# A change to a kernel

A Trainium2 kernel in raw Bass. Each change is traced through the code before it is run; then its result is given, and at the end why.

## The inputs

The reference program's inputs, by name, type and shape:

~~~text
x: float32 [4096, 128]
adj: int32 [4096, 4096]
L0_gnn_Wq: float32 [128, 128]
L0_gnn_Wk: float32 [128, 128]
L0_ffn_Wg: float32 [128, 8]
L0_ffn_bg: float32 [8]
L0_ffn_bias: float32 [8]
L0_ffn_W1: float32 [8, 128, 256]
L0_ffn_b1: float32 [8, 256]
L0_ffn_W2: float32 [8, 256, 128]
L0_ffn_b2: float32 [8, 128]
~~~

## The kernel

This version passes the check below. Parts that the changes do not touch are left out, as marked.

~~~python
from contextlib import ExitStack
import concourse.bass as bass
from concourse import mybir
F32 = mybir.dt.float32
F16 = mybir.dt.float16
BF16 = mybir.dt.bfloat16
I32 = mybir.dt.int32
ALU = mybir.AluOpType
ACT = mybir.ActivationFunctionType
AX_X = mybir.AxisListType.X
P = 128
SUB = 4
PAIR = 2
AHEAD = 4
# ... lines 15 to 17 left out
W_SCALE = 64.0
# ... lines 19 to 22 left out
def gnn_moe_layer(nc, x, adj, Wq, Wk, Wg, bg, bias, W1, b1, W2, b2, out):
    N, D = x.shape
    E_N, _, F = W1.shape
    T = N // P
    CH = SUB * P
    C = N // CH
    SW = PAIR * P
    S = N // SW
    QS = 4
    QW = QS * SW
    NQ = N // QW
    FB = F // P
    B = E_N * FB
# ... lines 36 to 41 stand in the diff
        def sb(name, shape, dt):
            return ctx.enter_context(nc.sbuf_tensor(name, shape, dt))
        def ps(name, shape, dt):
            return ctx.enter_context(nc.psum_tensor(name, shape, dt))
        def sem(name):
            return ctx.enter_context(nc.semaphore(name))
        base = sb("base", [P, T, D], F32)
        xn = sb("xn", [P, T, D], F32)
        xa = sb("xa", [P, T, D + 1], F16)
        xl = sb("xl", [P, T, D], BF16)
        kqh = sb("kqh", [P, 2, N], F16)
        kql = sb("kql", [P, 2, N], BF16)
        adj_in = sb("adj_in", [P, 2, SUB, QW], I32)
        noedge = sb("noedge", [P, RING, SUB, SW], BF16)
        e_f = sb("e_f", [P, 2, PAIR * CH], F32)
        e_h = sb("e_h", [P, 2, PAIR * CH], F16)
        e_l = sb("e_l", [P, 2, PAIR * CH], BF16)
        w1h = sb("w1h", [P, E_N * F], F16)
        w1l = sb("w1l", [P, E_N * F], BF16)
# ... lines 61 to 67 stand in the diff
        wg = sb("wg", [P, E_N], F32)
        wgh = sb("wgh", [P, E_N], F16)
        wgl = sb("wgl", [P, E_N], BF16)
# ... lines 71 to 79 stand in the diff
        ident_h = sb("ident_h", [P, P], F16)
        ident_b = sb("ident_b", [P, P], BF16)
        mask_i = sb("mask_i", [P, P], BF16)
# ... lines 83 to 85 left out
        mv = sb("mv", [P, T, 2], F32)
        veps = sb("veps", [P, T], F32)
        rstd = sb("rstd", [P, T], F32)
        xc = sb("xc", [P, 2, SUB, D], F32)
        xth = sb("xth", [P, 2, CH], F16)
        xtl = sb("xtl", [P, 2, CH], BF16)
        ss = sb("ss", [P, 2, SUB * 2], F32)
        rn = sb("rn", [P, 2, SUB * 2], F32)
        den = sb("den", [P, 2, SUB], F32)
# ... lines 95 to 101 left out
        kn, kch, kcl = e_f, e_h, e_l
        sq = noedge[:, AHEAD:].rearrange("p (u r) s j -> p u (r s j)", u=2).bitcast(F32)
        h_f = w1_in[:, 0:2 * CH].rearrange("p (u n) -> p u n", u=2)
        h_h = w1_in[:, 2 * CH:3 * CH].bitcast(F16).rearrange("p (u n) -> p u n", u=2)
        h_l = w1_in[:, 3 * CH:4 * CH].bitcast(BF16).rearrange("p (u n) -> p u n", u=2)
        x2h, x2l = kqh[:, 0, :], kql[:, 0, :]
        ps_s = ps("ps_s", [P, 2, PAIR * CH], F32)
        ps_o = ps("ps_o", [P, SUB, 2 * P], F32)
        ps_z = ps("ps_z", [P, CH], F32)
        ps_y = ps("ps_y", [P, SUB, D], F32)
        kq_rows = [ps_s[:, 0, :], ps_o[:].rearrange("p s d -> p (s d)")]
        y_of = [ps_y[:], ps_o[:, 0:2, :].rearrange("p s (h d) -> p (s h) d", d=D)]
        x_in = [sem(f"x_in{i}") for i in range(4)]
        w_in = sem("w_in")
        wff_in = sem("wff_in")
        adj_s = [sem("adj_in0"), sem("adj_in1")]
        b2_moved = sem("b2_moved")
        out_s = sem("out_s")
        k_set = sem("k_set")
        k_ok = sem("k_ok")
# ... lines 122 to 127 stand in the diff
        xc_ok = sem("xc_ok")
        xa_ok = sem("xa_ok")
        xn_ok = sem("xn_ok")
        xl_ok = sem("xl_ok")
        xt_ps = sem("xt_ps")
        xth_ok = sem("xth_ok")
        xtl_ok = sem("xtl_ok")
        kq_ps = sem("kq_ps")
        sq_ok = sem("sq_ok")
        ss_ok = sem("ss_ok")
        rn_ok = sem("rn_ok")
        kn_ok = sem("kn_ok")
        kch_ok = sem("kch_ok")
        kcl_ok = sem("kcl_ok")
        kt_ps = sem("kt_ps")
        kth_ok = sem("kth_ok")
        ktl_ok = sem("ktl_ok")
        conv = sem("conv")
        s_ps = sem("s_ps")
        e_ok = sem("e_ok")
        eh_ok = sem("eh_ok")
        el_ok = sem("el_ok")
        pv = sem("pv")
# ... lines 151 to 157 left out
        g_ps = sem("g_ps")
        g_rd = sem("g_rd")
# ... lines 160 to 165 stand in the diff
        y_ps = sem("y_ps")
        done = sem("done")
# ... lines 168 to 173 stand in the diff
            for n in range(lo, 1):
                turn(n, n % 2)
            with eng.Fori(1, C - 4, 2) as n1:
                for k in range(2):
                    turn(n1 + k, 1 - k)
            for n in range(C - 3, C + 1):
                turn(n, n % 2)
# ... lines 181 to 187 left out
        def _(sp):
            for i in range(4):
                n = T // 4
                sp.dma_start(base[:, i * n:(i + 1) * n, :],
                             x.rearrange("(i t p) d -> i p t d", i=4, p=P)[i]).then_inc(x_in[i], 16)
# ... lines 193 to 199 stand in the diff
                load_adj(0, q)
            with sp.Fori(1, C) as c:
                for q in range(NQ):
                    sp.wait_ge(conv, c * S + QS * (q - 1))
                    load_adj(c, q)
            with sp.Fori(0, C) as c:
                sp.wait_ge(done, c + 1)
                sp.dma_start(out.rearrange("(c s p) d -> c p s d", s=SUB, p=P)[c],
                             base[:, bass.ds(c * SUB, SUB), :]).then_inc(out_s, 16)
            sp.wait_ge(out_s, 16 * C)
        @block.gpsimd
        def _(pool):
# ... lines 212 to 218 stand in the diff
                                        pattern=[[-1, P]], channel_multiplier=1).then_inc(k_ok, 1)
            nc.gpsimd.affine_select(out=least[:], in_=least[:], compare_op=ALU.is_ge, fill=0.0, base=0,
                                    pattern=[[-1, E_N], [1, E_N]], channel_multiplier=0).then_inc(k_ok, 1)
            for i in range(4):
                pool.wait_ge(st_ok, i + 1)
                r = slice(i * T // 4, (i + 1) * T // 4)
                nc.gpsimd.tensor_tensor(rstd[:, r], veps[:, r], half[:, r], ALU.pow).then_inc(rs_ok, 1)
            def turn(n, u):
                if exists(n + 2):
                    pool.wait_ge(xa_ok, n + 3)
                    t = bass.ds((n + 2) * SUB, SUB)
                    nc.gpsimd.tensor_tensor(xl[:, t, :], xc[:, u], xa[:, t, 0:D], ALU.subtract).then_inc(xl_ok, 1)
# ... lines 231 to 237 stand in the diff
        @block.scalar
        def _(act):
# ... lines 240 to 296 stand in the diff
            def gate(c):
                act.wait_ge(g_d, c + 1)
                A.activation(pe_[:], lg[:], ACT.Exp).then_inc(g_e, 1)
# ... lines 300 to 336 stand in the diff
            pe.wait_ge(k_ok, 5)
            pe.wait_ge(w_in, 7 * 16)
            for k in range(2):
# ... lines 340 to 374 stand in the diff
                pe.wait_ge(conv, n + 1)
                p = n & (S - 1)
                ch = bass.ds(((n >> (S.bit_length() - 1)) & (C - 1)) * CH, CH)
                for b in range(PAIR):
                    o = ps_s[:, u, b * CH:(b + 1) * CH]
                    j = bass.ds(p * SW + b * P, P)
                    for s in range(SUB):
                        M.matmul(o[:, s * P:(s + 1) * P],
# ... lines 383 to 386 left out
                    mm = M.matmul(o, kql[:, 1, j], kqh[:, 0, ch], start=False, stop=True, skip_group_check=True)
                mm.then_inc(s_ps, 1)
            def attend(n, p, u):
                pe.wait_ge(el_ok, n + 1)
                for b in range(PAIR):
                    j = p * PAIR + b
                    for s in range(SUB):
                        w = slice(b * CH + s * P, b * CH + (s + 1) * P)
                        M.matmul(ps_o[:, s, 0:D + 1], e_h[:, u, w], tile(xa, j), start=False, stop=False,
                                 skip_group_check=True)
                        M.matmul(ps_o[:, s, 0:D], e_h[:, u, w], tile(xl, j), start=False, stop=False,
                                 skip_group_check=True)
# ... lines 399 to 421 stand in the diff
                pe.wait_ge(l2_x, c + 1)
                for s in range(SUB):
                    mm = M.transpose(ps_z[:, s * P:(s + 1) * P], xc[:, 0, s, :], ident[:])
                mm.then_inc(t_ps, 1)
            def gate(c):
                pe.wait_ge(t_l, c + 1)
                for s in range(SUB):
                    o = ps_z[:, s * E_N:(s + 1) * E_N]
                    i = bass.ds(c * CH + s * P, P)
                    M.matmul(o, x2h[:, i], wgh[:], start=True, stop=False)
                    M.matmul(o, x2h[:, i], wgl[:], start=False, stop=False)
                    mm = M.matmul(o, x2l[:, i], wgh[:], start=False, stop=True)
                mm.then_inc(g_ps, 1)
            def clear():
# ... lines 436 to 441 stand in the diff
                if not ffn:
                    def turn(p0, first=False):
                        for k in range(QS):
                            n = c * S + p0 + k
                            pe.wait_ge(e_ok, n + 1)
                            scores(n + 2, k % 2)
                            if first and k == 0:
                                if c > 0:
                                    pe.wait_ge(o_free, c)
                                clear()
                            attend(n, p0 + k, k % 2)
                    turn(0, first=True)
                    for lo, hi, prepare in ((QS, MID, transposes), (MID, LATE, gate), (LATE, S, None)):
                        with pe.Fori(lo, hi - QS + 1, QS) as p0:
                            turn(p0)
# ... lines 457 to 459 left out
                for p in range(S):
                    u, n, m = p % 2, c * S + p, (c - LAG) * B + p
                    if p == MID:
# ... lines 463 to 469 stand in the diff
                    if p == 0:
                        pe.wait_ge(o_free, c)
                        clear()
                    elif p == MID - 1:
                        pe.wait_ge(h_ok, m + 1)
                        transposes(c - 1)
# ... lines 476 to 518 stand in the diff
            q_rows = T // 4
            def stats(i):
                dve.wait_ge(x_in[i], 16)
                for t in range(i * q_rows, (i + 1) * q_rows):
                    V.bn_stats(st[:, t, :], base[:, t, :])
                dve.drain()
                for t in range(i * q_rows, (i + 1) * q_rows):
                    V.bn_aggr(mv[:, t, :], st[:, t, :])
                dve.drain()
                r = slice(i * q_rows, (i + 1) * q_rows)
                V.tensor_scalar(veps[:, r], mv[:, r, 1], LN_EPS, None, ALU.add).then_inc(st_ok, 1)
            def turn(n, u):
                if exists(n):
                    dve.wait_ge(rn_ok, n + 1)
                    V.scalar_tensor_tensor(kn[:, u].rearrange("p (a d) -> p a d", d=D),
# ... lines 534 to 581 stand in the diff
            def low(n, u):
                dve.wait_ge(eh_ok, n + 1)
                V.tensor_tensor(e_l[:, u], e_f[:, u], e_h[:, u], ALU.subtract).then_inc(el_ok, 1)
            def hidden(m, u):
                dve.wait_ge(hh_ok, m + 1)
                V.tensor_tensor(h_l[:, u], h_f[:, u], h_h[:, u], ALU.subtract).then_inc(hl_ok, 1)
            def gather(m, c, e, y=ps_y):
                dve.wait_ge(y_ps, m + 1)
                for s in range(SUB):
                    V.scalar_tensor_tensor(tile(base, c * SUB + s), y[:, s, :],
                                           cw[:, bass.ds(c & 1, 1), s, bass.ds(e, 1)].rearrange("p a e -> p (a e)"),
                                           tile(base, c * SUB + s), ALU.mult, ALU.add)
                dve.drain()
# ... lines 595 to 614 stand in the diff
                                           ALU.mult, ALU.add)
                dve.drain()
            def second_stats(c):
                for s in range(SUB):
                    V.bn_stats(st[:, s, :], tile(base, c * SUB + s))
                dve.drain()
                for s in range(SUB):
                    V.bn_aggr(mv[:, s, :], st[:, s, :])
                dve.drain()
                V.tensor_scalar(veps[:, 0:SUB], mv[:, 0:SUB, 1], LN_EPS, None, ALU.add).then_inc(l2_st, 1)
            def normalise(c):
                dve.wait_ge(l2_rs, c + 1)
                for s in range(SUB):
                    V.tensor_scalar(xc[:, 0, s, :], tile(base, c * SUB + s), mv[:, s, 0:1], rstd[:, s:s + 1],
                                    ALU.subtract, ALU.mult)
                dve.drain().then_inc(l2_x, 1)
            def transposed(c):
                dve.wait_ge(t_h, c + 1)
                ch = bass.ds(c * CH, CH)
                V.tensor_tensor(x2l[:, ch], ps_z[:], x2h[:, ch], ALU.subtract).then_inc(t_l, 1)
            def read_gate(c):
                dve.wait_ge(g_ps, c + 1)
                V.scalar_tensor_tensor(lg[:], ps_z[:, 0:SUB * E_N].rearrange("p (s e) -> p s e", e=E_N),
                                       1.0 / W_SCALE, gb[:, 0:1, :].broadcast_to([P, SUB, E_N]),
                                       ALU.mult, ALU.add).then_inc(g_rd, 1)
                dve.drain()
            def rank_gate(c):
                V.tensor_tensor(lg[:], lg[:], gb[:, 1:2, :].broadcast_to([P, SUB, E_N]), ALU.add)
                dve.drain()
                for s in range(SUB):
                    V.tensor_tensor(diff[:, s], lg[:, s:s + 1, :].broadcast_to([P, E_N, E_N]),
                                    lg[:, s, :].unsqueeze(2).broadcast_to([P, E_N, E_N]), ALU.subtract)
                V.tensor_reduce(top[:, 0], lg[:], AX_X, ALU.max)
                dve.drain()
                for s in range(SUB):
                    V.tensor_tensor(diff[:, s], diff[:, s], least[:], ALU.is_ge)
                V.tensor_tensor(lg[:], lg[:], top[:, 0].unsqueeze(2).broadcast_to([P, SUB, E_N]),
                                ALU.subtract).then_inc(g_d, 1)
                dve.drain()
                V.tensor_reduce(rank[:], diff[:], AX_X, ALU.add)
                dve.drain()
            def weigh(c):
                dve.wait_ge(g_e, c + 1)
                V.scalar_tensor_tensor(rank[:], rank[:], 2.0, pe_[:], ALU.is_lt, ALU.mult)
                dve.drain()
                V.tensor_reduce(top[:, 0], rank[:], AX_X, ALU.add)
                dve.drain()
                V.reciprocal(top[:, 1], top[:, 0])
                dve.drain()
# ... lines 664 to 666 left out
                dve.drain()
# ... lines 668 to 672 left out
            def b2_part(i):
                if i == 0:
                    V.tensor_scalar(b2_in[:, 0, :], b2_in[:, 0, :], W_SCALE, None, ALU.mult)
                    dve.drain()
                V.tensor_copy(b2_s[:, i, :], b2_in[:, i, :]).then_inc(b2_ok, 1)
                if i < 2:
# ... lines 679 to 684 stand in the diff
                    u, n, m = p % 2, c * S + p, (c - LAG) * B + p
                    q, k = p // QS + 1, p % QS
                    if ffn:
                        hidden(m, u)
                    if prep and p == MID - 1:
                        transposed(c - 1)
                    if prep and p == LATE - 1:
# ... lines 692 to 696 left out
                    if not (last and p == S - 1):
                        if prep or p > 0:
                            dve.wait_ge(pv, n)
                        low(n + 1, 1 - u)
                    if p == S - 1:
                        finish(c)
                    if ffn and u == 1:
# ... lines 704 to 754 stand in the diff
def kernel(**inputs):
    import numpy as _np
# ... lines 757 to 772 left out
~~~

## The check

Each version is built for the chip and then run in the instruction-level simulator with its race detector on. The run must end, and the outputs must be finite and agree with the reference within bounds. A version can fail by a data race, a semaphore race, a deadlock, NaN or inf, wrong values, a read of memory that it has not written, or a refusal by the build. The simulator fills memory that was never written with NaN and refuses most reads of bytes that still belong to an earlier tile. The race detector takes semaphore waits and drains, with what follows from them, as order. Queue order serves between TensorE's matmuls and transposes, except in the row-tile case below; on another engine it does not order a compute instruction's write after an earlier compute instruction's read, whatever the distance. It also counts as data races, when nothing orders them, two engines on one PSUM bank and 32-partition quadrant, reads included; two matmuls from different row tiles of one tiling mode into one bank and quadrant; and two Pool instructions in which different Q7 cores both read or both write the same 16 partitions, the cores being counted from each operand's start partition. A wait on an engine's compute instruction covers its earlier compute instructions. Most reads of SBUF or PSUM bytes last written under another tensor's name are refused, padding included.

## Change 1, to the kernel above

~~~diff
--- before.py
+++ after.py
@@ -36,6 +36,7 @@
     LAG = 2
     MID, LATE = S // 2, 3 * S // 4
     PREP = 4
+    PIECES = 8
     SC = 1.0 / (UNIT_SCALE * UNIT_SCALE)
     assert B == S and D == P and FB == PAIR
     with ExitStack() as ctx:
@@ -61,7 +62,7 @@
         w2h = sb("w2h", [P, B * D], F16)
         w2l = sb("w2l", [P, B * D], BF16)
         w1_in = sb("w1_in", [P, E_N * F], F32)
-        w2_in = adj_in[:, 1, 0:2, :].bitcast(F32).rearrange("p s n -> p (s n)")
+        w2_in = sb("w2_in", [P, B * D], F32)
         wkq_in = sb("wkq_in", [P, 2, D], F32)
         wkqh = sb("wkqh", [P, 2 * D], F16)
         wkql = sb("wkql", [P, 2 * D], BF16)
@@ -71,9 +72,9 @@
         gb = sb("gb", [P, 2, E_N], F32)
         b1_in = sb("b1_in", [B, P], F32)
         b1c = sb("b1c", [P, B], F32)
-        b2_in = sb("b2_in", [1, 3, E_N * D], F32)
-        b2_s = sb("b2_s", [1, 3, E_N * D], BF16)
-        b2_p = sb("b2_p", [3, E_N * D], BF16)
+        b2_in = sb("b2_in", [E_N, 3, D], F32)
+        b2_s = sb("b2_s", [E_N, 3, D], BF16)
+        b2_p = sb("b2_p", [3, E_N, D], BF16)
         ones3 = sb("ones3", [3, P], BF16)
         zero1 = sb("zero1", [1, 2 * D], F16)
         ident = sb("ident", [P, P], F32)
@@ -122,6 +123,7 @@
         wt_ps = sem("wt_ps")
         w_h = sem("w_h")
         w_l = sem("w_l")
+        wff_h = sem("wff_h")
         b2_ok = sem("b2_ok")
         st_ok = sem("st_ok")
         rs_ok = sem("rs_ok")
@@ -160,6 +162,7 @@
         g_d = sem("g_d")
         g_e = sem("g_e")
         z_ps = sem("z_ps")
+        left_z = sem("left_z")
         h_ok = sem("h_ok")
         hh_ok = sem("hh_ok")
         hl_ok = sem("hl_ok")
@@ -168,6 +171,10 @@
         block = ctx.enter_context(nc.Block())
         def tile(m, t):
             return m[:, bass.ds(t, 1), :].rearrange("p a d -> p (a d)")
+        def piece(i, parts):
+            k, n = divmod(i, PIECES // 2)
+            w = E_N * F // (PIECES // 2)
+            return parts[k], (w1_in, w2_in)[k], slice(n * w, (n + 1) * w)
         def exists(n):
             return not isinstance(n, int) or 0 <= n < C
         def turns(eng, lo, turn):
@@ -193,7 +200,7 @@
             rows = adj.rearrange("(c s p) (q w) -> c q p s w", s=SUB, p=P, w=QW)
             def load_adj(c, q):
                 sp.dma_start(adj_in[:, q % 2], rows[c, q]).then_inc(adj_s[q % 2], 16)
-            sp.wait_ge(w_l, 3)
+            sp.wait_ge(wff_in, 32)
             for q in range(NQ):
                 if q >= 2:
                     sp.wait_ge(conv, QS * (q - 1))
@@ -212,7 +219,7 @@
             for m, v in ((ident, 0.0), (ident_h, 0.0), (ident_b, 0.0), (mask_i, 0.0), (half, -0.5),
                          (least, LEAST), (ones3, 1.0), (zero1, 0.0)):
                 nc.gpsimd.memset(m[:], v).then_inc(k_set, 1)
-            nc.gpsimd.memset(xa[:, :, D:D + 1], 1.0).then_inc(k_set, 1)
+            nc.gpsimd.memset(xa[:, :, D:D + 1], 2.0).then_inc(k_set, 1)
             pool.wait_ge(k_set, 9)
             for m, v in ((ident, 1.0), (ident_h, 1.0), (ident_b, 1.0), (mask_i, MASK)):
                 nc.gpsimd.affine_select(out=m[:], in_=m[:], compare_op=ALU.not_equal, fill=v, base=0,
@@ -231,7 +238,10 @@
                 if exists(n + 1):
                     pool.wait_ge(ss_ok, n + 2)
                     nc.gpsimd.tensor_tensor(rn[:, 1 - u], ss[:, 1 - u], half[:, 0:2 * SUB], ALU.pow).then_inc(rn_ok, 1)
-            turns(pool, -2, turn)
+                if exists(n):
+                    pool.wait_ge(kch_ok, n + 1)
+                    nc.gpsimd.tensor_tensor(kcl[:, u], kn[:, u], kch[:, u], ALU.subtract).then_inc(kcl_ok, 1)
+            turns(pool, -3, turn)
             with pool.Fori(0, C) as c:
                 pool.wait_ge(l2_st, c + 1)
                 nc.gpsimd.tensor_tensor(rstd[:, 0:SUB], veps[:, 0:SUB], half[:, 0:SUB], ALU.pow).then_inc(l2_rs, 1)
@@ -240,57 +250,56 @@
             A = nc.scalar
             for dst, src in ((wkq_in[:, 0, :], Wk), (wkq_in[:, 1, :], Wq),
                              (b1_in[:], b1.rearrange("e (b f) -> (e b) f", f=P)), (wg[:], Wg),
-                             (b2_in[:, 0, :], b2.rearrange("(a e) d -> a (e d)", a=1)),
+                             (b2_in[:, 0, :], b2),
                              (gb[:, 0, :], bg.rearrange("(a e) -> a e", a=1).broadcast_to([P, E_N])),
                              (gb[:, 1, :], bias.rearrange("(a e) -> a e", a=1).broadcast_to([P, E_N]))):
                 act.dma_start(dst, src).then_inc(w_in, 16)
             act.dma_start(w1_in[:].rearrange("p (e f) -> p e f", e=E_N),
                           W1.rearrange("e d f -> d e f")).then_inc(wff_in, 16)
-            act.dma_start(w2_in.rearrange("p (g d) -> p g d", d=D),
+            act.dma_start(w2_in[:].rearrange("p (g d) -> p g d", d=D),
                           W2.rearrange("e (b f) d -> f (e b) d", f=P)).then_inc(wff_in, 16)
             act.wait_ge(wt_ps, 1)
             A.activation(wkqh[:], ps_y[:, 0:2, :].rearrange("p a d -> p (a d)"), ACT.Copy, scale=W_SCALE).then_inc(w_h, 1)
             A.activation(b1c[:], ps_y[:, 2, 0:B], ACT.Copy)
             A.activation(wgh[:], wg[:], ACT.Copy, scale=W_SCALE).then_inc(w_h, 1)
             def turn(n, u):
+                if exists(n):
+                    act.wait_ge(kn_ok, n + 1)
+                    if exists(n - 2):
+                        act.wait_ge(kt_ps, n - 1)
+                    A.activation(kch[:, u], kn[:, u], ACT.Copy).then_inc(kch_ok, 1)
                 if exists(n - 1):
                     act.wait_ge(kt_ps, n)
                     A.activation(kqh[:, :, bass.ds((n - 1) * CH, CH)],
                                  ps_s[:, 1, 0:CH].bitcast(F16).rearrange("p (k i) -> p k i", k=2),
                                  ACT.Copy).then_inc(kth_ok, 1)
-                if exists(n):
-                    act.wait_ge(kn_ok, n + 1)
-                    A.activation(kch[:, u], kn[:, u], ACT.Copy).then_inc(kch_ok, 1)
-                if exists(n + 1):
-                    act.wait_ge(kq_ps, n + 2)
-                    A.activation(sq[:, 1 - u], kq_rows[1 - u], ACT.Square).then_inc(sq_ok, 1)
                 if exists(n + 2):
-                    t = bass.ds((n + 2) * SUB, SUB)
-                    act.wait_ge(xc_ok, n + 3)
-                    A.activation(xa[:, t, 0:D], xc[:, u], ACT.Copy).then_inc(xa_ok, 1)
-                    act.wait_ge(xt_ps, n + 3)
-                    A.activation(xth[:, u], ps_z[:], ACT.Copy).then_inc(xth_ok, 1)
-                    A.activation(xn[:, t, :], xc[:, u], ACT.Copy).then_inc(xn_ok, 1)
-            turn(-2, 0)
-            turn(-1, 1)
-            act.wait_ge(wff_in, 32)
-            A.activation(w2h[:], w2_in, ACT.Copy, scale=W_SCALE).then_inc(w_h, 1)
-            A.activation(w1h[:], w1_in[:], ACT.Copy, scale=W_SCALE).then_inc(w_h, 1)
-            turns(act, 0, turn)
-            def exps(n, u):
+                    act.wait_ge(kq_ps, n + 3)
+                    A.activation(sq[:, u], kq_rows[u], ACT.Square).then_inc(sq_ok, 1)
+                if exists(n + 3):
+                    t = bass.ds((n + 3) * SUB, SUB)
+                    act.wait_ge(xc_ok, n + 4)
+                    A.activation(xa[:, t, 0:D], xc[:, 1 - u], ACT.Copy).then_inc(xa_ok, 1)
+                    act.wait_ge(xt_ps, n + 4)
+                    A.activation(xth[:, 1 - u], ps_z[:], ACT.Copy).then_inc(xth_ok, 1)
+                    A.activation(xn[:, t, :], xc[:, 1 - u], ACT.Copy).then_inc(xn_ok, 1)
+            turns(act, -3, turn)
+            def exps(n, u, between=None):
                 act.wait_ge(s_ps, n + 1)
                 A.activation(e_f[:, u], ps_s[:, u], ACT.Exp, scale=SC).then_inc(e_ok, 1)
+                if between:
+                    between()
                 act.wait_ge(e_ok, n + 1)
                 A.activation(e_h[:, u], e_f[:, u], ACT.Copy).then_inc(eh_ok, 1)
-            def hidden(m, p, u, src, others=False):
+            def hidden(m, p, u):
                 act.wait_ge(z_ps, m + 1)
-                if others:
-                    act.wait_ge(hl_ok, m - 1)
-                A.activation(h_f[:, u], src, ACT.Relu, scale=1.0 / W_SCALE, bias=b1c[:, bass.ds(p, 1)]).then_inc(h_ok, 1)
+                A.activation(h_f[:, u], ps_z[:], ACT.Relu, scale=1.0 / W_SCALE, bias=b1c[:, bass.ds(p, 1)]).then_inc(h_ok, 1)
                 act.wait_ge(h_ok, m + 1)
-                if others:
-                    act.wait_ge(y_ps, m - 1)
                 A.activation(h_h[:, u], h_f[:, u], ACT.Copy).then_inc(hh_ok, 1)
+            def weights_high(i):
+                dst, src, r = piece(i, (w1h, w2h))
+                act.wait_ge(wff_in, 32)
+                A.activation(dst[:, r], src[:, r], ACT.Copy, scale=W_SCALE).then_inc(wff_h, 1)
             def transposed(c):
                 act.wait_ge(t_ps, c + 1)
                 A.activation(x2h[:, bass.ds(c * CH, CH)], ps_z[:], ACT.Copy).then_inc(t_h, 1)
@@ -300,37 +309,46 @@
             exps(0, 0)
             def chunk(c, ffn, last):
                 prep = not isinstance(c, int) or c > 0
+                c_is_first = not prep
                 for p in range(S):
                     u, n = p % 2, c * S + p
                     if ffn:
-                        hidden((c - LAG) * B + p, p, u, ps_z[:])
+                        hidden((c - LAG) * B + p, p, u)
                     if not (last and p == S - 1):
                         if prep or p > 0:
                             act.wait_ge(el_ok, n)
                             act.wait_ge(pv, n)
-                        exps(n + 1, 1 - u)
-                    if prep and p == MID - 1:
-                        transposed(c - 1)
-                    if prep and p == LATE:
+                        exps(n + 1, 1 - u, (lambda: transposed(c - 1)) if prep and p == MID - 1 else None)
+                    if c_is_first and 2 <= p < 2 + PIECES:
+                        weights_high(p - 2)
+                    if prep and p == LATE + 1:
                         gate(c - 1)
-                    if not ffn and c == 0 and p == LATE:
+                    if c_is_first and p == S - 1:
                         act.wait_ge(b2_ok, 3)
                         for i in range(3):
-                            act.dma_start(b2_p[i:i + 1, :], b2_s[:, i, :]).then_inc(b2_moved, 16)
+                            act.dma_start(b2_p[i:i + 1], b2_s[:, i:i + 1, :]).then_inc(b2_moved, 16)
             chunk_loops(act, chunk)
-            def experts(c, lo, hi):
-                with act.Fori(lo, hi - 1, 2) as e0:
-                    for v in range(2):
-                        for u in range(FB):
-                            p = (e0 + v) * FB + u
-                            hidden(c * B + p, p, u, ps_s[:, v, u * CH:(u + 1) * CH], others=True)
-            experts(C - 2, 0, PREP + 2)
-            transposed(C - 1)
-            experts(C - 2, PREP + 2, PREP + 4)
-            gate(C - 1)
-            if PREP + 4 < E_N:
-                experts(C - 2, PREP + 4, E_N)
-            experts(C - 1, 0, E_N)
+            for g in range(LAG * E_N):
+                c, e, v = C - LAG + g // E_N, g % E_N, g % 2
+                if g < 2:
+                    act.wait_ge(el_ok, C * S - 1 + g)
+                    act.wait_ge(pv, C * S - 1 + g)
+                for u in range(FB):
+                    p = e * FB + u
+                    m, w = c * B + p, slice(u * CH, (u + 1) * CH)
+                    act.wait_ge(left_z, g * FB + u + 1)
+                    if g >= 2:
+                        act.wait_ge(hl_ok, m - 3)
+                    A.activation(e_f[:, v, w], ps_s[:, v, w], ACT.Relu, scale=1.0 / W_SCALE,
+                                 bias=b1c[:, p:p + 1]).then_inc(h_ok, 1)
+                    act.wait_ge(h_ok, m + 1)
+                    if g >= 2:
+                        act.wait_ge(y_ps, m - 3)
+                    A.activation(e_h[:, v, w], e_f[:, v, w], ACT.Copy).then_inc(hh_ok, 1)
+                if g == PREP + 1:
+                    transposed(C - 1)
+                elif g == PREP + 3:
+                    gate(C - 1)
         @block.tensor
         def _(pe):
             M = nc.tensor
@@ -340,35 +358,37 @@
                 M.transpose(ps_y[:, k, :], wkq_in[:, k, :], ident[:])
             M.transpose(ps_y[:, 2, 0:B], b1_in[:], ident[0:B, 0:B]).then_inc(wt_ps, 1)
             def turn(n, u):
-                if exists(n + 1):
-                    pe.wait_ge(xth_ok, n + 2)
-                    pe.wait_ge(xtl_ok, n + 2)
-                    for s in range(SUB):
-                        o = kq_rows[1 - u][:, s * 2 * D:(s + 1) * 2 * D]
-                        t = slice(s * P, (s + 1) * P)
-                        M.matmul(o, xth[:, 1 - u, t], wkqh[:], start=True, stop=False)
-                        M.matmul(o, xth[:, 1 - u, t], wkql[:], start=False, stop=False)
-                        mm = M.matmul(o, xtl[:, 1 - u, t], wkqh[:], start=False, stop=True)
-                    mm.then_inc(kq_ps, 1)
-                if exists(n + 2):
-                    pe.wait_ge(xc_ok, n + 3)
-                    for s in range(SUB):
-                        mm = M.transpose(ps_z[:, s * P:(s + 1) * P], xc[:, u, s, :], ident[:])
-                    mm.then_inc(xt_ps, 1)
-                if exists(n):
-                    pe.wait_ge(kch_ok, n + 1)
-                    pe.wait_ge(kcl_ok, n + 1)
+                if exists(n - 1):
+                    pe.wait_ge(kcl_ok, n)
+                    if exists(n - 2):
+                        pe.wait_ge(kth_ok, n - 1)
+                        pe.wait_ge(ktl_ok, n - 1)
                     for s in range(SUB):
                         for k in range(2):
                             i = slice((2 * s + k) * D, (2 * s + k + 1) * D)
                             w = slice((k * SUB + s) * P, (k * SUB + s + 1) * P)
-                            M.transpose(ps_s[:, 1, 0:CH].bitcast(F16)[:, w], kch[:, u, i], ident_h[:])
-                            mm = M.transpose(ps_s[:, 1, CH:2 * CH].bitcast(BF16)[:, w], kcl[:, u, i], ident_b[:])
+                            M.transpose(ps_s[:, 1, 0:CH].bitcast(F16)[:, w], kch[:, 1 - u, i], ident_h[:])
+                            mm = M.transpose(ps_s[:, 1, CH:2 * CH].bitcast(BF16)[:, w], kcl[:, 1 - u, i], ident_b[:])
                     mm.then_inc(kt_ps, 1)
-            turn(-2, 0)
+                if exists(n + 2):
+                    pe.wait_ge(xth_ok, n + 3)
+                    pe.wait_ge(xtl_ok, n + 3)
+                    for s in range(SUB):
+                        o = kq_rows[u][:, s * 2 * D:(s + 1) * 2 * D]
+                        t = slice(s * P, (s + 1) * P)
+                        M.matmul(o, xth[:, u, t], wkqh[:], start=True, stop=False)
+                        M.matmul(o, xth[:, u, t], wkql[:], start=False, stop=False)
+                        mm = M.matmul(o, xtl[:, u, t], wkqh[:], start=False, stop=True)
+                    mm.then_inc(kq_ps, 1)
+                if exists(n + 3):
+                    pe.wait_ge(xc_ok, n + 4)
+                    for s in range(SUB):
+                        mm = M.transpose(ps_z[:, s * P:(s + 1) * P], xc[:, 1 - u, s, :], ident[:])
+                    mm.then_inc(xt_ps, 1)
+            turn(-3, 1)
             pe.wait_ge(w_h, 1)
             pe.wait_ge(w_l, 1)
-            turns(pe, -1, turn)
+            turns(pe, -2, turn)
             pe.wait_ge(kth_ok, C)
             pe.wait_ge(ktl_ok, C)
             def scores(n, u):
@@ -399,23 +419,24 @@
                         mm = M.matmul(ps_o[:, s, 0:D + 1], e_l[:, u, w], tile(xa, j), start=False, stop=True,
                                       skip_group_check=True)
                 mm.then_inc(pv, 1)
-            def hidden(m, c, p, dst):
+            def hidden(c, p, dst):
                 ch = bass.ds(c * CH, CH)
                 f = bass.ds(p * P, P)
                 M.matmul(dst, w1h[:, f], x2h[:, ch], start=True, stop=False)
                 M.matmul(dst, w1h[:, f], x2l[:, ch], start=False, stop=False)
-                M.matmul(dst, w1l[:, f], x2h[:, ch], start=False, stop=True).then_inc(z_ps, 1)
-            def project(m, e, u, y=ps_y):
+                return M.matmul(dst, w1l[:, f], x2h[:, ch], start=False, stop=True)
+            def project(m, e, u, y=ps_y, parts=(h_h, h_l)):
                 pe.wait_ge(hl_ok, m + 1)
                 if u == 0:
-                    M.matmul(y[:], ones3[:], b2_p[:, bass.ds(e * D, D)].unsqueeze(1).broadcast_to([3, SUB, D]),
+                    M.matmul(y[:], ones3[:], b2_p[:, bass.ds(e, 1), :].broadcast_to([3, SUB, D]),
                              start=True, stop=False, skip_group_check=True)
                 d = bass.ds((e * FB + u) * D, D)
+                hi, lo = parts
                 for s in range(SUB):
                     w = slice(s * P, (s + 1) * P)
-                    M.matmul(y[:, s, :], h_h[:, u, w], w2h[:, d], start=False, stop=False, skip_group_check=True)
-                    M.matmul(y[:, s, :], h_h[:, u, w], w2l[:, d], start=False, stop=False, skip_group_check=True)
-                    mm = M.matmul(y[:, s, :], h_l[:, u, w], w2h[:, d], start=False, stop=(u == FB - 1),
+                    M.matmul(y[:, s, :], hi[:, u, w], w2h[:, d], start=False, stop=False, skip_group_check=True)
+                    M.matmul(y[:, s, :], hi[:, u, w], w2l[:, d], start=False, stop=False, skip_group_check=True)
+                    mm = M.matmul(y[:, s, :], lo[:, u, w], w2h[:, d], start=False, stop=(u == FB - 1),
                                   skip_group_check=True)
                 mm.then_inc(y_ps, 1)
             def transposes(c):
@@ -436,6 +457,11 @@
                 for s in range(0, SUB, 2):
                     M.matmul(ps_o[:, s:s + 2, :], zero1[:, 0:P], zero1[:].unsqueeze(1).broadcast_to([1, 2, 2 * D]),
                              start=True, stop=True, skip_group_check=True)
+            def left_blocks(g):
+                c, e = C - LAG + g // E_N, g % E_N
+                for u in range(FB):
+                    p = e * FB + u
+                    hidden(c, p, ps_s[:, g % 2, u * CH:(u + 1) * CH]).then_inc(left_z, 1)
             scores(0, 0)
             scores(1, 1)
             def chunk(c, ffn, last):
@@ -463,7 +489,7 @@
                         pe.wait_ge(t_l, c)
                     elif p == LATE:
                         pe.wait_ge(g_rd, c)
-                    hidden(m, c - LAG, p, ps_z[:])
+                    hidden(c - LAG, p, ps_z[:]).then_inc(z_ps, 1)
                     if not (last and p >= S - 2):
                         pe.wait_ge(e_ok, n + 1)
                         scores(n + 2, u)
@@ -476,43 +502,30 @@
                     elif p == LATE - 1:
                         pe.wait_ge(h_ok, m + 1)
                         gate(c - 1)
+                    elif last and p >= S - 2:
+                        pe.wait_ge(e_ok, n + 1)
+                        left_blocks(p - (S - 2))
                     attend(n, p, u)
                     project(m, p // FB, u)
             chunk(0, False, False)
             chunk(1, False, False)
             pe.wait_ge(b2_moved, 48)
-            pe.wait_ge(w_h, 4)
+            pe.wait_ge(wff_h, PIECES)
+            pe.wait_ge(w_l, 1 + PIECES)
             with pe.Fori(LAG, C - 1) as c:
                 chunk(c, True, False)
             chunk(C - 1, True, True)
-            def blocks(c, e, v):
+            for g in range(LAG * E_N):
+                c, e, v = C - LAG + g // E_N, g % E_N, g % 2
+                parts = [m[:, v, :].rearrange("p (u n) -> p u n", u=2) for m in (e_h, e_l)]
                 for u in range(FB):
-                    p = e * FB + u
-                    hidden(c * B + p, c, p, ps_s[:, v, u * CH:(u + 1) * CH])
-            def outputs(c, e, v):
-                for u in range(FB):
-                    project(c * B + e * FB + u, e, u, y_of[v])
-            def experts(c, lo, hi):
-                with pe.Fori(lo, hi - 1, 2) as e0:
-                    for v in range(2):
-                        blocks(c, e0 + v + 1, 1 - v)
-                        outputs(c, e0 + v, v)
-            def last_experts(c):
-                blocks(c, E_N - 1, 1)
-                outputs(c, E_N - 2, 0)
-                if c + 1 < C:
-                    blocks(c + 1, 0, 0)
-                outputs(c, E_N - 1, 1)
-            blocks(C - 2, 0, 0)
-            experts(C - 2, 0, PREP)
-            transposes(C - 1)
-            experts(C - 2, PREP, PREP + 2)
-            gate(C - 1)
-            if PREP + 2 < E_N - 2:
-                experts(C - 2, PREP + 2, E_N - 2)
-            last_experts(C - 2)
-            experts(C - 1, 0, E_N - 2)
-            last_experts(C - 1)
+                    project(c * B + e * FB + u, e, u, y_of[v], parts)
+                if g == PREP:
+                    transposes(C - 1)
+                elif g == PREP + 2:
+                    gate(C - 1)
+                if g + 2 < LAG * E_N:
+                    left_blocks(g + 2)
         @block.vector
         def _(dve):
             V = nc.vector
@@ -534,48 +547,41 @@
                                            kq_rows[u].rearrange("p (a d) -> p a d", d=D), UNIT_SCALE,
                                            rn[:, u].unsqueeze(2).broadcast_to([P, 2 * SUB, D]),
                                            ALU.mult, ALU.mult).then_inc(kn_ok, 1)
-                if exists(n - 1):
-                    dve.wait_ge(kt_ps, n)
-                    V.tensor_copy(kql[:, :, bass.ds((n - 1) * CH, CH)],
-                                  ps_s[:, 1, CH:2 * CH].bitcast(BF16).rearrange("p (k i) -> p k i", k=2)).then_inc(ktl_ok, 1)
                 if exists(n + 2):
-                    if exists(n):
-                        dve.wait_ge(xn_ok, n + 1)
-                        dve.wait_ge(xl_ok, n + 1)
-                    for s in range(SUB):
-                        t = (n + 2) * SUB + s
-                        V.tensor_scalar(xc[:, u, s, :], tile(base, t), mv[:, bass.ds(t, 1), 0], rstd[:, bass.ds(t, 1)],
-                                        ALU.subtract, ALU.mult)
-                    dve.drain().then_inc(xc_ok, 1)
-                if isinstance(n, int) and n == -2:
-                    stats(2)
-                if exists(n):
-                    dve.wait_ge(kch_ok, n + 1)
-                    V.tensor_tensor(kcl[:, u], kn[:, u], kch[:, u], ALU.subtract).then_inc(kcl_ok, 1)
+                    dve.wait_ge(xth_ok, n + 3)
+                    V.tensor_tensor(xtl[:, u], ps_z[:], xth[:, u], ALU.subtract).then_inc(xtl_ok, 1)
                 if exists(n + 1):
                     dve.wait_ge(sq_ok, n + 2)
                     V.tensor_reduce(ss[:, 1 - u], sq[:, 1 - u].rearrange("p (a d) -> p a d", d=D), AX_X, ALU.add)
                     dve.drain()
                     V.tensor_scalar(ss[:, 1 - u], ss[:, 1 - u], (W_SCALE * COS_EPS) ** 2, None,
                                     ALU.max).then_inc(ss_ok, 1)
-                if exists(n + 2):
-                    dve.wait_ge(xth_ok, n + 3)
-                    V.tensor_tensor(xtl[:, u], ps_z[:], xth[:, u], ALU.subtract).then_inc(xtl_ok, 1)
+                if exists(n + 3):
+                    if exists(n + 1):
+                        dve.wait_ge(xn_ok, n + 2)
+                        dve.wait_ge(xl_ok, n + 2)
+                    for s in range(SUB):
+                        t = (n + 3) * SUB + s
+                        V.tensor_scalar(xc[:, 1 - u, s, :], tile(base, t), mv[:, bass.ds(t, 1), 0],
+                                        rstd[:, bass.ds(t, 1)], ALU.subtract, ALU.mult)
+                    dve.drain().then_inc(xc_ok, 1)
+                if exists(n - 1):
+                    dve.wait_ge(kt_ps, n)
+                    V.tensor_copy(kql[:, :, bass.ds((n - 1) * CH, CH)],
+                                  ps_s[:, 1, CH:2 * CH].bitcast(BF16).rearrange("p (k i) -> p k i", k=2)).then_inc(ktl_ok, 1)
             stats(0)
             stats(1)
             dve.wait_ge(rs_ok, 1)
-            turn(-2, 0)
+            turn(-3, 1)
             dve.wait_ge(w_h, 2)
             V.scalar_tensor_tensor(wkql[:], ps_y[:, 0:2, :].rearrange("p a d -> p (a d)"), W_SCALE, wkqh[:],
                                    ALU.mult, ALU.subtract).then_inc(w_l, 1)
             V.scalar_tensor_tensor(wgl[:], wg[:], W_SCALE, wgh[:], ALU.mult, ALU.subtract)
+            turn(-2, 0)
+            stats(2)
             stats(3)
-            turn(-1, 1)
-            dve.wait_ge(w_h, 4)
-            V.scalar_tensor_tensor(w2l[:], w2_in, W_SCALE, w2h[:], ALU.mult, ALU.subtract).then_inc(w_l, 1)
-            V.scalar_tensor_tensor(w1l[:], w1_in[:], W_SCALE, w1h[:], ALU.mult, ALU.subtract).then_inc(w_l, 1)
             dve.wait_ge(rs_ok, 4)
-            turns(dve, 0, turn)
+            turns(dve, -1, turn)
             def convert(n, b, q):
                 V.tensor_scalar(noedge[:, bass.ds(n & (RING - 1), 1)].rearrange("p a s j -> p (a s) j"),
                                 adj_in[:, b, :, q * SW:(q + 1) * SW], 0, None, ALU.is_le).then_inc(conv, 1)
@@ -595,20 +601,18 @@
             def finish(c):
                 dve.wait_ge(pv, (c + 1) * S)
                 V.tensor_scalar(den[:, 0], ps_o[:, :, D], TINY, None, ALU.max)
+                dve.drain()
+                V.reciprocal(den[:, 1], den[:, 0])
                 V.tensor_scalar(self_w[:], ps_o[:, :, D], 0.0, 0.5, ALU.is_le, ALU.mult)
-                dve.drain()
-                V.reciprocal(den[:, 1], den[:, 0])
-                V.tensor_scalar(self_w[:], self_w[:], 0.5, None, ALU.add)
-                dve.drain()
-                V.tensor_scalar(den[:, 1], den[:, 1], 0.5, None, ALU.mult)
                 dve.drain()
                 for s in range(SUB):
                     t = c * SUB + s
                     last = V.scalar_tensor_tensor(tile(base, t), ps_o[:, s, 0:D], den[:, 1, s:s + 1], tile(base, t),
                                                   ALU.mult, ALU.add)
                 last.then_inc(o_free, 1)
-                dve.drain()
             def residual(c):
+                V.tensor_scalar(self_w[:], self_w[:], 0.5, None, ALU.add)
+                dve.drain()
                 for s in range(SUB):
                     t = c * SUB + s
                     V.scalar_tensor_tensor(tile(base, t), tile(xn, t), self_w[:, s:s + 1], tile(base, t),
@@ -679,6 +683,10 @@
                     dve.wait_ge(b2_ok, i + 1)
                     V.tensor_tensor(b2_in[:, i + 1, :], b2_in[:, i, :], b2_s[:, i, :], ALU.subtract)
                     dve.drain()
+            def weights_low(i):
+                (dst, hi), src, r = piece(i, ((w1l, w1h), (w2l, w2h)))
+                dve.wait_ge(wff_h, i + 1)
+                V.scalar_tensor_tensor(dst[:, r], src[:, r], W_SCALE, hi[:, r], ALU.mult, ALU.subtract).then_inc(w_l, 1)
             def chunk(c, ffn, last):
                 prep = not isinstance(c, int) or c > 0
                 for p in range(S):
@@ -704,51 +712,42 @@
                         gather(m, c - LAG, p // FB)
                     if prep and p in prepare:
                         prepare[p](c - 1)
-                    if not ffn and c == 0 and p >= LATE - 3 and p < LATE:
-                        b2_part(p - (LATE - 3))
+                    if not prep and 3 <= p < 3 + PIECES:
+                        weights_low(p - 3)
+                    if not prep and LATE <= p < LATE + 3:
+                        b2_part(p - LATE)
                 if ffn:
                     dve.drain().then_inc(done, 1)
             prepare = {0: residual, 2: second_stats, 4: normalise, LATE: rank_gate, LATE + 2: weigh}
             chunk_loops(dve, chunk)
-            def low_parts(c, e):
+            def left_low(g):
+                v = g % 2
                 for u in range(FB):
-                    hidden(c * B + e * FB + u, u)
-            def last_of(c, e):
-                return c * B + e * FB + FB - 1
-            def experts(c, lo, hi):
-                with dve.Fori(lo, hi - 1, 2) as e0:
-                    for v in range(2):
-                        low_parts(c, e0 + v + 1)
-                        gather(last_of(c, e0 + v), c, e0 + v, y_of[v])
-            low_parts(C - 2, 0)
-            residual(C - 1)
-            second_stats(C - 1)
-            experts(C - 2, 0, PREP - 2)
-            normalise(C - 1)
-            experts(C - 2, PREP - 2, PREP)
-            low_parts(C - 2, PREP + 1)
-            transposed(C - 1)
-            gather(last_of(C - 2, PREP), C - 2, PREP, y_of[0])
-            low_parts(C - 2, PREP + 2)
-            gather(last_of(C - 2, PREP + 1), C - 2, PREP + 1, y_of[1])
-            read_gate(C - 1)
-            rank_gate(C - 1)
-            if PREP + 2 < E_N - 2:
-                experts(C - 2, PREP + 2, E_N - 2)
-            for e in range(E_N - 2, E_N):
-                if e + 1 < E_N:
-                    low_parts(C - 2, e + 1)
-                else:
-                    low_parts(C - 1, 0)
-                gather(last_of(C - 2, e), C - 2, e, y_of[e % 2])
-                if e == E_N - 2:
+                    w = slice(u * CH, (u + 1) * CH)
+                    dve.wait_ge(hh_ok, (C - LAG) * B + g * FB + u + 1)
+                    V.tensor_tensor(e_l[:, v, w], e_f[:, v, w], e_h[:, v, w], ALU.subtract).then_inc(hl_ok, 1)
+            def left_gather(g):
+                gather((C - LAG) * B + g * FB + FB - 1, C - LAG + g // E_N, g % E_N, y_of[g % 2])
+            left_low(0)
+            for g in range(LAG * E_N):
+                if g + 1 < LAG * E_N:
+                    left_low(g + 1)
+                if g == PREP:
+                    transposed(C - 1)
+                left_gather(g)
+                if g == 0:
+                    residual(C - 1)
+                elif g == 1:
+                    second_stats(C - 1)
+                elif g == 2:
+                    normalise(C - 1)
+                elif g == PREP + 2:
+                    read_gate(C - 1)
+                    rank_gate(C - 1)
+                elif g == PREP + 3:
                     weigh(C - 1)
-            dve.drain().then_inc(done, 1)
-            experts(C - 1, 0, E_N - 2)
-            low_parts(C - 1, E_N - 1)
-            gather(last_of(C - 1, E_N - 2), C - 1, E_N - 2, y_of[0])
-            gather(last_of(C - 1, E_N - 1), C - 1, E_N - 1, y_of[1])
-            dve.drain().then_inc(done, 1)
+                if g % E_N == E_N - 1:
+                    dve.drain().then_inc(done, 1)
 _INS = ["x", "adj", "L0_gnn_Wq", "L0_gnn_Wk", "L0_ffn_Wg", "L0_ffn_bg", "L0_ffn_bias",
         "L0_ffn_W1", "L0_ffn_b1", "L0_ffn_W2", "L0_ffn_b2"]
 _OUTS = [((4096, 128), "float32")]
~~~

### Trace

1. The hunks, in order:
- `PIECES = 8`. `w2_in` becomes its own tensor, and `b2_in`, `b2_s`, `b2_p` are laid out by expert.
- Semaphores `wff_h` and `left_z`, and the helper `piece`.
- SP waits `wff_in` 32. The `xa` last column becomes 2.0.
- Pool takes over `kcl`; the prologue starts at -3.
- ACT: prologue reordered, weights cast in pieces, `transposed` inside `exps`, gate at LATE + 1, tail unrolled into `e_f`/`e_h`.
- PE: prologue reordered, `hidden` returns its instruction, `left_blocks`, tail unrolled.
- DVE: prologue reordered, `finish`/`residual` split, `weights_low`, later `b2_part`, tail unrolled.

2. Sizes. C=8, S=16, T=32, E_N=8, FB=2, B=16. `w2_in` adds 8 KiB per partition. `b2_in` falls from 12 KiB to 1.5 KiB and `b2_s` from 6 KiB to 0.75 KiB. The total shrinks.

3. The 2.0 column. The accumulated column is now twice the sum, so its reciprocal already holds the removed factor 0.5. `self_w` tests only `is_le` 0, and its `+0.5` moves to `residual`. The doubling is exact, and numerators use columns 0:D, which are unchanged. Values agree.

4. `finish` has lost its last drain. Could `residual` read `base` too early? `residual` issues its `self_w` add and then `dve.drain()` before touching `base`, which covers `finish`'s writes. `den[:, 1]` and `self_w` are drained before use. `o_free` rides on the last ps_o reader, and a wait on it covers the earlier ones. The Trainium skill's "VectorE: DVE Perf Modes" says that queue order does not make a same-engine read-after-write safe; here an explicit drain stands in each pair.

5. Prologue slots. Chunk n+3 has parity 1-u, n+2 has u, n-1 has 1-u; all match. The loop runs n=1..4, so n+3 reaches at most 7. At n=1, `exists(n-2)` is true for a register, but the waits are for value 0 and pass.

6. Prologue PSUM. PE writes kq(n+2) into `kq_rows[u]`, last read by kn(n) and sq(n). PE waits `xtl_ok` n+3, and DVE issues kn(n) before xtl(n+2); kn(n) came after sq(n) through ss and rn. ps_z is rewritten by transposes(n+3) only after `xth_ok` and `xtl_ok` n+3. kt(n-1) waits `kth_ok` and `ktl_ok` n-1, the copies of chunk n-2, so both ps_s[:,1] banks are free.

7. Prologue SBUF. kn(n) overwrites chunk n-2, read by ACT kch and Pool kcl. DVE waits `rn_ok` n+1; Pool issues kcl(n-2) before rn(n), so it is covered. kch(n) waits `kt_ps` n-1, and kcl(n) waits `kch_ok` n+1, which inherits that. sq(n+2) follows `kq_ps` n+3, then `xtl_ok` n+3, then ss(n). xth(n+3) waits `xt_ps` n+4, issued after kq(n+2), hence after the read of n+1. xc(n+3) waits `xn_ok` and `xl_ok` n+2; xn follows the `xt_ps` wait, so PE's read is also over.

8. Can the prologue deadlock? Pool enters its turns only after `st_ok` 4. DVE turn(-3) makes xc(0). Turn(-2) waits `xth_ok` 1, which needs only PE turn(-3) and ACT turn(-3), and makes xc(1) with no Pool wait. Then stats 2 and 3 run. PE's `w_l` 1 comes from DVE after turn(-3). Middle trip n=3: kn(3) needs rn(3) from Pool turn 2, fed by ss(3) of DVE turn 2; kch(3) needs kt(1) from PE turn 2; kt(2) needs kcl(2) from Pool turn 2 and ktl(1) from the end of DVE turn 2; ss(4) needs sq(4) of ACT turn 2. Last, n=8: only kt(7), kth(7), ktl(7). No cycle. `rs_ok` 1 covers chunks 0 and 1; `rs_ok` 4 precedes xc(2).

9. Weights. `piece` gives 512 columns, four pieces per matrix. ACT casts piece i at p=i+2, DVE takes it at p=i+3 after `wff_h` i+1. PE waits `wff_h` 8 and `w_l` 9, matching 1+8 increments. Does `h_f` overwrite `w1_in` early? ACT waits `z_ps`, posted after PE's `w_l` wait, so no.

10. b2. DVE parts run at p=12..14; ACT waits `b2_ok` 3 at p=15 after exps(16), and DVE needs only exps(15) before part 2. The DMA goes from `[8,1,128]` to `[1,8,128]`: equal counts in the same order, with partitions stepped by dim 0 only on both sides. Whether the builder insists on equal shapes is not shown. The matmul operand `[3,1,128]` broadcasts to `[3,4,128]`, with row order equal to expert order. PE waits 48, all three DMAs.

11. `transposed` inside `exps` at p=7. `e_ok` is posted first. In an ffn chunk, PE's transposes wait `h_ok`, already given. In chunk 1 the exact call stands in omitted lines; even after attend(7), that attend needs only low(7), made at DVE p=6. Gate at p=13 follows `g_d` of p=12 and precedes `weigh` at 14. It closes.

12. Tail start. At p=14 of chunk 7, PE waits `e_ok` 127 and fills ps_s[:,0]; at p=15, `e_ok` 128 and ps_s[:,1]. ACT g=0 waits `el_ok` and `pv` 127, g=1 waits 128: exactly the last users of each `e_f`/`e_h`/`e_l` slot. Counts of h, hh, hl and y stand at 96 after chunk 7, and m starts at 96.

13. Tail middle, g=4: m=104, 105. `hl_ok` 101, 102 and `y_ps` 101, 102 cover m-4 in the same halves. PE project(4) waits `hl_ok`, so ACT has read ps_s[:,0] before left_blocks(6). y_of[v] reuse: left_low(g) comes after gather(g-2) with its drain. PE transposes chunk 7 after project(4); `l2_x` 8 came from g=2. ACT answers after g=5, whose blocks PE issued at g=3; DVE did left_low(5) before waiting `t_h`. No cycle.

14. Tail crossing to chunk 7: PE gate(7) at g=6 waits `t_l` 8, then left_blocks(8) reads x2h of chunk 7. DVE ranks at g=6, ACT exponentiates after g=7, DVE left_low(8) needs ACT g=8, which is reachable, then `weigh` runs before gather(8). `left_z` reaches 32 for g=15. `done` gets 6+2=8 with drains.

15. Forecast: no fault found. The riskiest new access is Pool's `kcl` in `e_l`/`e_f`, closed by `act.wait_ge(kt_ps, n - 1)` and Pool's order of kcl(n-2) before rn(n). The residual doubt is the b2 DMA's differing shapes. A pass is expected.

Verdict before the run: it passes the check (chance of passing: 85 in 100).

### Result

The version passed the check.

## Why change 1 passed

A near version deadlocked:

~~~text
DeadlockException: Deadlock detected!
simulate(): machine quiescent with 32 timeline(s) still parked — deadlock:
  core 0 I-1261: parked on SemWait { wait: SyncWait { sync_type: semaphore, id: 119, ant_name: Some("xc_ok"), wait_mode: sem_ge_imm, wait_value: Some(3), wait_reg: None }, receive_overhead_ns: 29 }
  core 0 I-158: parked on SemWait { wait: SyncWait { sync_type: semaphore, id: 117, ant_name: Some("st_ok"), wait_mode: sem_ge_imm, wait_value: Some(4), wait_reg: None }, receive_overhead_ns: 35 }
[cut]
~~~

From that version to this one:

~~~diff
--- before.py
+++ after.py
@@ -163,4 +163,5 @@
         g_e = sem("g_e")
         z_ps = sem("z_ps")
+        left_z = sem("left_z")
         h_ok = sem("h_ok")
         hh_ok = sem("hh_ok")
@@ -336,5 +337,5 @@
                     p = e * FB + u
                     m, w = c * B + p, slice(u * CH, (u + 1) * CH)
-                    act.wait_ge(z_ps, m + 1)
+                    act.wait_ge(left_z, g * FB + u + 1)
                     if g >= 2:
                         act.wait_ge(hl_ok, m - 3)
@@ -419,10 +420,10 @@
                                       skip_group_check=True)
                 mm.then_inc(pv, 1)
-            def hidden(m, c, p, dst):
+            def hidden(c, p, dst):
                 ch = bass.ds(c * CH, CH)
                 f = bass.ds(p * P, P)
                 M.matmul(dst, w1h[:, f], x2h[:, ch], start=True, stop=False)
                 M.matmul(dst, w1h[:, f], x2l[:, ch], start=False, stop=False)
-                M.matmul(dst, w1l[:, f], x2h[:, ch], start=False, stop=True).then_inc(z_ps, 1)
+                return M.matmul(dst, w1l[:, f], x2h[:, ch], start=False, stop=True)
             def project(m, e, u, y=ps_y, parts=(h_h, h_l)):
                 pe.wait_ge(hl_ok, m + 1)
@@ -461,5 +462,5 @@
                 for u in range(FB):
                     p = e * FB + u
-                    hidden(c * B + p, c, p, ps_s[:, g % 2, u * CH:(u + 1) * CH])
+                    hidden(c, p, ps_s[:, g % 2, u * CH:(u + 1) * CH]).then_inc(left_z, 1)
             scores(0, 0)
             scores(1, 1)
@@ -489,5 +490,5 @@
                     elif p == LATE:
                         pe.wait_ge(g_rd, c)
-                    hidden(m, c - LAG, p, ps_z[:])
+                    hidden(c - LAG, p, ps_z[:]).then_inc(z_ps, 1)
                     if not (last and p >= S - 2):
                         pe.wait_ge(e_ok, n + 1)
@@ -579,9 +580,7 @@
             turn(-2, 0)
             stats(2)
-            dve.wait_ge(rs_ok, 3)
-            turn(-1, 1)
             stats(3)
             dve.wait_ge(rs_ok, 4)
-            turns(dve, 0, turn)
+            turns(dve, -1, turn)
             def convert(n, b, q):
                 V.tensor_scalar(noedge[:, bass.ds(n & (RING - 1), 1)].rearrange("p a s j -> p (a s) j"),
~~~

The change makes each prologue turn of DVE lean on Pool sooner. In `turn(n, u)` with `exists(n + 1)`, DVE waits `xl_ok, n + 2` before it makes chunk n+3. The first such turn is -1, which needs `xl_ok` 1. Pool gives that only inside its turns, and it enters those after its loop `pool.wait_ge(st_ok, i + 1)` has reached 4. The fourth `st_ok` comes from `stats(3)`.

The order `stats(2)`, `stats(3)`, `dve.wait_ge(rs_ok, 4)`, `turns(dve, -1, turn)` therefore keeps the kernel alive. Turns -3 and -2 need no Pool turn, since `exists(n + 1)` is false there.

The near version ran `turn(-1, 1)` before `stats(3)`. DVE would stop at `xl_ok` 1, so `stats(3)` never runs. I-158, waiting for `st_ok` 4, is Pool's wait. I-1261, waiting for `xc_ok` 3, is likely ACT or PE in its turn -1, waiting for the chunk 2 that DVE never made. DVE's own line is not among the printed ones, so its place is read from the code. The rule is the code's: an in-order queue cannot pass a wait whose increment depends on a later instruction of that same queue.

The trace in hindsight. The forecast was right. Step 8 decided it: "Pool enters its turns only after `st_ok` 4", then xc(1) "with no Pool wait", then "stats 2 and 3 run". It does not spell out that turn -1 is the first to need `xl_ok`, and step 15 ranks Pool's `kcl` as the riskiest place instead. Recounted: `rs_ok` 1 covers tiles 0 to 7, which are chunks 0 and 1; `w_l` ends at 9; the tail's m starts at 96; `left_z` reaches 32; `done` reaches 8. Step 11 rested partly on omitted lines. Step 10 left open whether the builder takes the b2 DMA's differing shapes; the pass settles that for the build and the simulator, not for a chip.

To carry over. When a prologue is reordered across engines, find the first turn whose wait needs another engine's main loop, and check that everything that engine waits for before its loop is issued ahead of that turn.
